# A change to a kernel

A Trainium2 kernel in raw Bass. Each change is traced through the code before it is run; then its result is given, and at the end why.

## The kernel

This version passes the check below. Parts that the changes do not touch are left out, as marked.

~~~python
from contextlib import ExitStack
import concourse.bass as bass
from concourse import mybir
F32 = mybir.dt.float32
I32 = mybir.dt.int32
BF16 = mybir.dt.bfloat16
U32 = mybir.dt.uint32
F32R = mybir.dt.float32r
ALU = mybir.AluOpType
ACT = mybir.ActivationFunctionType
AX = mybir.AxisListType
P = 128
BIG = 1.0e30
EPS = 1e-5
SLOPE = 0.2
def build(nc, x, src, dst, gW, att_src, att_dst, g_bias, gW_res, ln1_g, ln1_b, ln2_g, ln2_b,
          f_w1, f_b1, f_w2, f_b2, Wr, br, ln_g, ln_b, W1, b1, W2, b2, out):
    N, D = x.shape
    HEADS, HD = att_src.shape
    HID = f_w1.shape[1]
    E = Wr.shape[1]
    KC = D // P
    MC = HID // P
    NT = -(-N // P)
    NB = -(-NT // 4)
    EB = 256
    NEB = dst.shape[0] // EB
    WIN = NT + 1
    GS = 8
    NG = -(-(NEB + NT - 1) // GS)
    NSTEP = NG * GS
    NK = -(-NSTEP // P)
    GT = 2 * GS
    HC = HD + 1
    AGG = HEADS * HC
    ROW = AGG + HEADS
    WROW = ROW + HEADS
# ... lines 38 to 40 left out
    CAP = -(-N // SLOT) * SLOT + SLOT
    XROW = D + 1 + E
    NGB = 4
    ctx = ExitStack()
    with ctx:
        pe, dve, act, pool, sp = nc.tensor, nc.vector, nc.scalar, nc.gpsimd, nc.sync
        def sem(name):
            return ctx.enter_context(nc.semaphore(name))
        def dram(name, shape, dt=F32):
            return nc.dram_tensor(name, shape, dt, kind="Internal").ap()
# ... lines 51 to 59 left out
        def rows_of(b):
            return slice(4 * b * P, (4 * b + tiles_of(b)) * P)
        node_table = dram("node_table", [NT * P, ROW])
# ... lines 63 to 68 stand in the diff
        WSZ = KC * HID
        PIECE = 512
        NPIECE = 2 * WSZ // PIECE
        split_w = dram("split_w", [E, 2, 2, P, WSZ])
        bank = [ctx.enter_context(nc.psum_tensor(f"bank{i}", [P, 512], F32)) for i in range(8)]
        def keep(name, shape, dt=F32):
# ... lines 75 to 82 stand in the diff
                     for i in range(2)]
        filled = keep("filled", [P, E])
        wr_sb = keep("wr_sb", [P, KC, E])
# ... lines 86 to 92 left out
        win_mem = keep("win_mem", [P, WIN * WROW])
        win = cut(win_mem, 0, WIN, WROW)
# ... lines 95 to 111 stand in the diff
        o += 2 * KC * 512
        res_st = [part(o + i * 4 * D, 4, D) for i in range(2)]
# ... lines 114 to 118 left out
        att = part(o, 2, D)
        att_tmp = part(o + 2 * D, D)
# ... lines 121 to 130 stand in the diff
        first_w = part(PB0 + 400, NEB)
        iota_b = part(PB0 + 800, 400).bitcast(I32)
        le = part(PB0 + 1200, NEB)
        rows_i = part(PB0 + 1600, NK, EB).bitcast(I32)
# ... lines 135 to 162 stand in the diff
        piece_hi, piece_lo = ([sb1(f"piece_{n}{i}", [P, PIECE], F32R) for i in range(2)] for n in ("hi", "lo"))
        early.close()
        middle = ExitStack()
        def sb2(name, shape, dt=F32):
            return middle.enter_context(nc.sbuf_tensor(name, shape, dt))
# ... lines 168 to 201 left out
        def sb3(name, shape, dt=F32):
            return late.enter_context(nc.sbuf_tensor(name, shape, dt))
# ... lines 204 to 230 left out
        pool_const, dve_const, dve_step, act_step, pool_step = (
            sem(n) for n in ("pool_const", "dve_const", "dve_step", "act_step", "pool_step"))
        x_loaded = [sem(f"x_loaded{i}") for i in range(3)]
        win_set = sem("win_set")
# ... lines 235 to 237 left out
        h_made, h_kept, r_made, res_added = sem("h_made"), sem("h_kept"), sem("r_made"), sem("res_added")
# ... lines 239 to 242 left out
        rows_gathered, new_ready, last_ready = sem("rows_gathered"), sem("new_ready"), sem("last_ready")
        steps_stored = sem("steps_stored")
# ... lines 245 to 260 stand in the diff
        def nodes_sp():
# ... lines 262 to 298 left out
        def step(ins):
            ins.then_inc(dve_step, 1)
            dve_steps[0] += 1
            return dve_steps[0]
        def stats_of(srcs, which):
            stats, mv, _ = norm_bufs[which]
# ... lines 305 to 312 left out
        def normalize(j, to, xt, which):
            _, mv, rstd = norm_bufs[which]
            return dve.tensor_scalar(to, xt, mv[:, j, 0:1], rstd[:, j:j + 1], ALU.subtract, ALU.mult)
        def inverse_root(n, which):
            _, mv, rstd = norm_bufs[which]
            return pool.tensor_tensor(rstd[:, 0:n], mv[:, 0:n, 1], neg_half[:, 0:n], ALU.pow)
# ... lines 319 to 327 stand in the diff
                    t = step(dve.tensor_tensor(att_tmp, Wc[:, k, 0:D], att[:, s, :], ALU.mult))
# ... lines 329 to 379 left out
        def nodes_pool():
            pool.memset(ident[:, :], 0.0).then_inc(pool_const, 1)
            pool.memset(ones[:, :], 1.0).then_inc(pool_const, 1)
            pool.memset(neg_half[:, :], -0.5).then_inc(pool_const, 1)
            pool.wait_ge(pool_const, 1)
            pool.affine_select(out=ident[:, :], in_=ident[:, :], compare_op=ALU.not_equal,
# ... lines 386 to 391 stand in the diff
                    for s in range(2):
# ... lines 393 to 395 left out
        def nodes_pe():
            for i in range(NB + 2):
# ... lines 398 to 417 left out
                        ins.then_inc(r_made, 1)
# ... lines 419 to 425 stand in the diff
                        if i - 1 in COLS:
                            pe.wait_ge(cols_copied, 2 * NK * (COLS.index(i - 1) + 1) - 1 + k)
# ... lines 428 to 431 left out
        def nodes_act():
            for i in range(NB + 2):
# ... lines 434 to 443 left out
                if 1 <= i <= NB:
# ... lines 445 to 449 left out
                    for k in range(KC):
                        act.wait_ge(x_turned, KC * b + k + 1)
                        act.activation(xnT[b % 2][:, k, 0:n * P], bank[k][:, 0:n * P], ACT.Identity,
                                       scale=g1[:, 0, k:k + 1], bias=g1[:, 1, k:k + 1]).then_inc(xnT_ready, 1)
# ... lines 454 to 456 left out
        def prep_sp(i):
# ... lines 458 to 460 left out
            if i == 2:
                with nc.allow_non_contiguous_dma(reason="one element per step"):
                    sp.wait_ge(steps_located, 2)
# ... lines 464 to 470 stand in the diff
                sp.wait_ge(last_ready, 1)
                sp.dma_start(step_last.rearrange("(c p) e -> p c e", p=P), rows_n).then_inc(steps_stored, 16)
        def prep_pool(i):
            if i == 0:
                pool.iota(iota_b[0:1, 0:NEB], pattern=[[1, NEB]], base=0, channel_multiplier=0).then_inc(pool_const, 1)
                pool.iota(kcol[:, :], pattern=[[P, NK]], base=0, channel_multiplier=1).then_inc(pool_const, 1)
            if i == 4:
                pool.wait_ge(steps_located, 1)
                for c in range(NK):
                    at = bass.IndirectOffsetOnAxis(ap=tk_i[:, c:c + 1], axis=0)
                    pool.indirect_dma_start(rows_i[:, c, :], None, dst_rows, at).then_inc(rows_gathered, 16)
                    pool.indirect_dma_start(rows_s[:, c, :].bitcast(I32), None, src_rows, at).then_inc(rows_gathered, 16)
# ... lines 483 to 489 stand in the diff
                    pe.wait_ge(last_ready, 1)
                else:
                    pe.wait_ge(src_as_float, 1)
                for q in range(NK * 2):
# ... lines 494 to 498 left out
                    else:
                        pe.wait_ge(cols_copied, 2 * NK * COLS.index(i) + q - 1)
                    source = {6: src_f[:, c, j * P:(j + 1) * P], 7: rows_d[:, c, 1 + j * P:1 + (j + 1) * P],
                              9: rows_n[:, c, j * P:(j + 1) * P]}[i]
                    pe.transpose(bank[bk][:, 0:P], source, ident[:, :]).then_inc(cols_turned, 1)
# ... lines 504 to 510 stand in the diff
                dve.wait_ge(dve_step, t)
                t = step(dve.memset(first_w[0:1, 0:1], 0.0))
                dve.wait_ge(dve_step, t)
                dve.tensor_tensor(first_w[0:1, :], first_w[0:1, :], iota_b[0:1, 0:NEB], ALU.add).then_inc(firsts_ready, 1)
# ... lines 515 to 537 left out
            if i == 3:
                wr = win_row[:, :].rearrange("o (g k) -> o g k", k=GS)
                dve.wait_ge(prep_loaded, 32)
# ... lines 541 to 546 stand in the diff
                    t = step(dve.tensor_tensor(win_word[:, :], win_word[:, :], win_delta[:, :, k], ALU.bitwise_or))
                    dve.wait_ge(dve_step, t)
            if i == 5:
                dve.wait_ge(rows_gathered, 16 * 2 * NK)
                t = step(dve.memset(rows_d[:, :, :], -1.0e6))
                dve.wait_ge(dve_step, t)
                for c in range(NK):
# ... lines 554 to 559 stand in the diff
                dve.tensor_scalar(rows_n, rows_n, -BIG, None, ALU.mult).then_inc(new_ready, 1)
            if i in COLS:
                target = {6: src_col, 7: dst_col, 9: last_col}[i]
                for q in range(NK * 2):
                    c, j, bk = q // 2, q % 2, q % 2
# ... lines 565 to 583 stand in the diff
            return range(N_PIECES * g // (NG - 2), N_PIECES * (g + 1) // (NG - 2)) if 0 <= g < NG - 2 else range(0)
# ... lines 585 to 587 left out
        def load_piece(i):
            e, which, q = piece_at(i)
            columns = (HID, D)[which]
            whole, part = (1, columns // PIECE) if columns >= PIECE else (PIECE // columns, 1)
            at, width = q // part * whole, min(columns, PIECE)
            if i >= 2:
                sp.wait_ge(piece_low, i - 1)
            sp.dma_start(piece_full[i % 2][:, :].rearrange("p (k c) -> p k c", k=whole),
                         W_pieces[which][e][:, at:at + whole, q % part * width:(q % part + 1) * width]).then_inc(piece_loaded[i % 2], 16)
        def store_piece(i):
            e, which, q = piece_at(i)
            sp.wait_ge(piece_high, i + 1)
# ... lines 600 to 620 stand in the diff
            pool.wait_ge(residual_written[0], 16 * ((NB + 1) // 2))
            pool.wait_ge(residual_written[1], 16 * (NB // 2))
            pool.wait_ge(h_kept, NT)
# ... lines 624 to 631 left out
        def edges_sp():
# ... lines 633 to 635 left out
            with nc.allow_non_contiguous_dma(reason="small vectors, one element per partition"):
# ... lines 637 to 639 left out
                for e in range(E):
# ... lines 641 to 866 stand in the diff
                        dve.wait_ge(cand_turned, n)
# ... lines 868 to 897 stand in the diff
        x1_written = [sem(f"x1_written{i}") for i in range(2)]
# ... lines 899 to 1162 left out
            def v(ins):
                dve.wait_ge(dve_step, step(ins))
# ... lines 1165 to 1342 left out
        def experts_sp():
# ... lines 1344 to 1347 left out
            sp.dma_start(sums[NT * P:, :].rearrange("(p i) c -> p i c", i=2), filling[:, :, 0:D]).then_inc(filled_sp, 16)
            sp.dma_start(expert_rows[E * CAP:, :].rearrange("(p i) c -> p i c", i=2), filling).then_inc(filled_sp, 16)
# ... lines 1350 to 1356 stand in the diff
                row[j] = sp.value_load(slot_i[0:1, 1, j:j + 1], min_val=0, max_val=E * CAP)
# ... lines 1358 to 1397 left out
            def v(ins):
                dve.wait_ge(dve_step, step(ins))
# ... lines 1400 to 1610 left out
~~~

## The check

Each version is built for the chip and then run in the instruction-level simulator with its race detector on. The run must end, and the outputs must be finite and agree with the reference within bounds. A version can fail by a data race, a semaphore race, a deadlock, NaN or inf, wrong values, a read of memory that it has not written, or a refusal by the build. The simulator fills memory that was never written with NaN and refuses most reads of bytes that still belong to an earlier tile. The race detector takes semaphore waits and drains, with what follows from them, as order. Queue order serves between TensorE's matmuls and transposes, except in the row-tile case below; on another engine it does not order a compute instruction's write after an earlier compute instruction's read, whatever the distance. It also counts as data races, when nothing orders them, two engines on one PSUM bank and 32-partition quadrant, reads included; two matmuls from different row tiles of one tiling mode into one bank and quadrant; and two Pool instructions in which different Q7 cores both read or both write the same 16 partitions, the cores being counted from each operand's start partition. A wait on an engine's compute instruction covers its earlier compute instructions. Most reads of SBUF or PSUM bytes last written under another tensor's name are refused, padding included.

## Change 1, to the kernel above

~~~diff
--- before.py
+++ after.py
@@ -63,6 +63,8 @@
         residual = dram("residual", [NT * P, D])
         step_new = dram("step_new", [NK * P, EB])
         step_last = dram("step_last", [NK * P, EB])
+        step_dst = dram("step_dst", [NK * P, EB], BF16)
+        step_same = dram("step_same", [NG, HEADS, GS])
         sums = dram("sums", [NT * P + SLOT, D])
         expert_rows = dram("expert_rows", [E * CAP + SLOT, XROW])
         step_win = dram("step_win", [NK * P, 1], I32)
@@ -75,8 +77,6 @@
             return ctx.enter_context(nc.sbuf_tensor(name, shape, dt))
         ident = keep("ident", [P, P])
         iota_row = keep("iota_row", [P, P])
-        iota16 = keep("iota16", [P, P], BF16)
-        ident16 = keep("ident16", [P, P], BF16)
         ones = keep("ones", [P, P])
         neg_half = keep("neg_half", [P, 8])
         norm_bufs = [[keep(f"{name}{i}", shape) for name, shape in (("stats", [P, 4, 6]), ("mv", [P, 4, 2]), ("rstd", [P, 4]))]
@@ -95,17 +95,18 @@
         early = ExitStack()
         def sb1(name, shape, dt=F32):
             return early.enter_context(nc.sbuf_tensor(name, shape, dt))
+        NOH = 3
         OH0 = NGB * GT * ROW
-        OT0 = OH0 + 2 * GT * P
-        edge_mem = sb1("edge_mem", [P, OT0 + 2 * GT * P])
+        OT0 = OH0 + NOH * GT * P
+        DR0 = OT0 + 2 * GT * P
+        END = DR0 + GT * P
+        edge_mem = sb1("edge_mem", [P, END])
         def part(offset, *shape):
             return cut(edge_mem, offset, *shape)
-        def half_part(offset):
-            return part(offset, GT * P // 2).bitcast(BF16).rearrange("p (t n) -> p t n", n=P)
         gath = [part(i * GT * ROW, GT, ROW) for i in range(NGB)]
-        onehot = [part(OH0 + i * GT * P, GT, P) for i in range(2)]
-        onehot16 = [half_part(OT0 + i * GT * P // 2) for i in range(2)]
-        onehot_t = [half_part(OT0 + (2 + i) * GT * P // 2) for i in range(2)]
+        onehot = [part(OH0 + i * GT * P, GT, P) for i in range(NOH)]
+        onehot_t = [part(OT0 + i * GT * P, GT * P) for i in range(2)]
+        dst_row = [part(DR0 + i * GT * P // 2, GT * P // 2).bitcast(BF16) for i in range(2)]
         xs = [part(i * 4 * D, 4, D) for i in range(3)]
         o = 12 * D
         xnT = [part(o + i * KC * 512, KC, 512) for i in range(2)]
@@ -121,10 +122,10 @@
         bias_b = part(o + 3 * D, D)
         src_col = sb1("src_col", [P, NK * P, 2], I32)
         dst_col = sb1("dst_col", [P, NK * P, 2])
-        last_col = sb1("last_col", [P, NK * P, 2])
-        win_row = sb1("win_row", [1, NSTEP], I32)
-        win_delta = sb1("win_delta", [1, NG, GS], I32)
+        last_col = sb1("last_col", [P, NK * P, 2], BF16)
         win_word = sb1("win_word", [1, NG], I32)
+        node_id = sb1("node_id", [P, 1])
+        node_id_i = sb1("node_id_i", [P, 1], I32)
         g1 = sb1("g1", [P, 2, KC])
         PB0 = OH0
         first = part(PB0, NEB).bitcast(I32)
@@ -135,28 +136,30 @@
         rows_s = part(PB0 + 1600 + NK * EB, NK, EB)
         rows_d = part(PB0 + 1600 + 2 * NK * EB, NK, EB + 2)
         rows_n = part(PB0 + 1600 + 3 * NK * EB + 16, NK, EB)
-        assert PB0 + 1600 + 4 * NK * EB + 16 <= OT0 + 2 * GT * P
+        rows_16 = part(PB0 + 1600 + 4 * NK * EB + 16, NK * EB // 2).bitcast(BF16).rearrange("p (c e) -> p c e", e=EB)
+        o = PB0 + 1600 + 4 * NK * EB + 16 + NK * EB // 2
+        win_row, win_delta = part(o, NSTEP)[0:1, :].bitcast(I32), part(o + NSTEP, NG, GS)[0:1, :, :].bitcast(I32)
+        same_row = part(o + 2 * NSTEP, NG, GS)[0:1, :, :]
+        assert o + 3 * NSTEP <= END - P
         src_f = rows_i[:, :, :].bitcast(F32)
         count = sb1("count", [P, 4 * 5])
         kf, tf, wf = count[:, 0:NK], count[:, NK:2 * NK], count[:, 2 * NK:3 * NK]
         kcol = sb1("kcol", [P, NK], I32)
         tk_i = sb1("tk_i", [P, NK], I32)
         wk_i = sb1("wk_i", [P, NK], I32)
-        iota_i = part(OT0 + 2 * GT * P - P, P).bitcast(I32)
+        iota_i = part(END - P, P).bitcast(I32)
         seg_new = [sb1(f"seg_new{i}", [HEADS * GS, EB]) for i in range(2)]
         seg_last = [sb1(f"seg_last{i}", [HEADS * GS, EB]) for i in range(2)]
         seg_max = sb1("seg_max", [HEADS * GS, EB])
         asrc = sb1("asrc", [P, 2, GS, HEADS])
-        cand = sb1("cand", [P, 3, 2, GS, HEADS + 1], BF16)
-        cand_rest = sb1("cand_rest", [P, 2, GS, HEADS])
-        old = sb1("old", [P, GS, 2 * HEADS])
-        newm = sb1("newm", [P, GS, HEADS])
-        nodeval = sb1("nodeval", [P, GS, 2 * HEADS])
-        parts = sb1("parts", [P, 3, GS, 2 * HEADS], BF16)
-        rest = sb1("rest", [P, GS, 2 * HEADS])
-        shift0 = sb1("shift0", [P, GS, HEADS])
+        cand = sb1("cand", [P, 2, GS, HEADS + 1])
+        same = [sb1(f"same{i}", [P, HEADS * GS]) for i in range(2)]
         absent = sb1("absent", [P, GS])
-        scale = [sb1(f"scale{i}", [P, GS, HEADS]) for i in range(2)]
+        newm, topped, before, shift0 = (sb1(n, [P, HEADS * GS]) for n in ("newm", "topped", "before", "shift0"))
+        run = sb1("run", [P, 2, HEADS * GS + 1])
+        summit = sb1("summit", [P, 2, HEADS * GS])
+        nodeval = [sb1(f"nodeval{i}", [P, 2, HEADS, GS]) for i in range(2)]
+        scale = [sb1(f"scale{i}", [P, HEADS, GS]) for i in range(2)]
         score = sb1("score", [P, GT, HEADS])
         wgt = sb1("wgt", [P, GT, HEADS])
         piece_full = [sb1(f"piece_full{i}", [P, PIECE]) for i in range(2)]
@@ -245,16 +248,18 @@
         cols_turned, cols_copied, src_as_float = sem("cols_turned"), sem("cols_copied"), sem("src_as_float")
         gathered = [sem(f"gathered{i}") for i in range(NGB)]
         seg_loaded = [sem(f"seg_loaded{i}") for i in range(2)]
-        oh_ready, oh_turned, oht_ready, oh_wide = sem("oh_ready"), sem("oh_turned"), sem("oht_ready"), sem("oh_wide")
-        asrc_ready, asrc_turned = sem("asrc_ready"), sem("asrc_turned")
-        scanned, masked = sem("scanned"), sem("masked")
-        cand_turned, cand_high, cand_left, cand_middle, cand_split = (
-            sem(n) for n in ("cand_turned", "cand_high", "cand_left", "cand_middle", "cand_split"))
-        maxima_made, maxima_read = sem("maxima_made"), sem("maxima_read")
-        scale_taken, scale_ready, parts_ready = sem("scale_taken"), sem("scale_ready"), sem("parts_ready")
+        rows_spread = [sem(f"rows_spread{i}") for i in range(2)]
+        oh_ready, oht_ready, asrc_ready, asrc_turned = (
+            sem(n) for n in ("oh_ready", "oht_ready", "asrc_ready", "asrc_turned"))
+        scanned, masked, cand_turned, cand_ready = (sem(n) for n in ("scanned", "masked", "cand_turned", "cand_ready"))
+        maxima_made, maxima_read, maxima_kept, nodes_taken = (
+            sem(n) for n in ("maxima_made", "maxima_read", "maxima_kept", "nodes_taken"))
+        running_ready, nodeval_ready, scale_taken, scale_ready = (
+            sem(n) for n in ("running_ready", "nodeval_ready", "scale_taken", "scale_ready"))
         edge_vals, scored, weights_ready, weighted = sem("edge_vals"), sem("scored"), sem("weights_ready"), sem("weighted")
         summed, added = sem("summed"), sem("added")
-        edge_setup = sem("edge_setup")
+        edge_setup, same_ready, same_stored, dst_ready = (
+            sem(n) for n in ("edge_setup", "same_ready", "same_stored", "dst_ready"))
         piece_loaded, piece_stored = ([sem(f"{n}{i}") for i in range(2)] for n in ("piece_loaded", "piece_stored"))
         piece_high, piece_low = sem("piece_high"), sem("piece_low")
         n_const = 2 * KC + 5
@@ -319,9 +324,8 @@
         def nodes_dve():
             dve.wait_ge(pool_const, 5)
             dve.tensor_copy(iota_row[:, :], iota_i).then_inc(dve_const, 1)
-            dve.tensor_copy(iota16[:, :], iota_i).then_inc(dve_const, 1)
-            dve.wait_ge(pool_const, 7)
-            dve.tensor_copy(ident16[:, :], ident[:, :]).then_inc(dve_const, 1)
+            dve.wait_ge(pool_const, 8)
+            dve.tensor_copy(node_id[:, :], node_id_i[:, :]).then_inc(dve_const, 1)
             dve.wait_ge(const_loaded, 16 * n_const)
             for k in range(KC):
                 for s in range(2):
@@ -386,6 +390,7 @@
                                fill=1.0, base=0, pattern=[[-1, P]], channel_multiplier=1).then_inc(pool_const, 1)
             pool.iota(iota_i, pattern=[[1, P]], base=0, channel_multiplier=0).then_inc(pool_const, 1)
             pool.iota(fill_id[:, :], pattern=[[1, 2]], base=NT * P, channel_multiplier=2).then_inc(pool_const, 1)
+            pool.iota(node_id_i[:, :], pattern=[[0, 1]], base=0, channel_multiplier=1).then_inc(pool_const, 1)
             pool.iota(slot_number[:, :], pattern=[[1, NS]], base=0, channel_multiplier=0).then_inc(pool_const, 1)
             for i in range(NB + 2):
                 if 1 <= i <= NB:
@@ -419,7 +424,7 @@
                 if 1 <= i <= NB:
                     b = i - 1
                     pe.wait_ge(normed, b + 1)
-                    pe.wait_ge(pool_const, 7)
+                    pe.wait_ge(pool_const, 8)
                     for k in range(KC):
                         if b >= 1:
                             pe.wait_ge(xnT_ready, KC * (b - 1) + k + 1)
@@ -464,7 +469,14 @@
                     sp.dma_start(step_win.rearrange("(c p) o -> p (c o)", p=P), wk_i[:, :]).then_inc(win_stored, 16)
                     sp.wait_ge(win_stored, 16)
                     sp.dma_start(win_row[:, :], step_win[0:NSTEP, :].rearrange("k o -> o k")).then_inc(prep_loaded, 16)
+            if i == 3:
+                with nc.allow_non_contiguous_dma(reason="runs of eight flags, once for each head"):
+                    sp.wait_ge(same_ready, 1)
+                    for h in range(HEADS):
+                        sp.dma_start(step_same[:, h, :].unsqueeze(0), same_row).then_inc(same_stored, 16)
             if i == 5:
+                sp.wait_ge(dst_ready, 1)
+                sp.dma_start(step_dst.rearrange("(c p) e -> p c e", p=P), rows_16).then_inc(steps_stored, 16)
                 sp.wait_ge(new_ready, 1)
                 sp.dma_start(step_new.rearrange("(c p) e -> p c e", p=P), rows_n).then_inc(steps_stored, 16)
             if i == 8:
@@ -483,7 +495,7 @@
         def prep_pe(i):
             if i == 0:
                 pe.wait_ge(firsts_ready, 1)
-                pe.wait_ge(pool_const, 7)
+                pe.wait_ge(pool_const, 8)
                 pe.matmul(bank[7][:, 0:NEB], ones[0:1, :], first_w[0:1, :], start=True, stop=True).then_inc(firsts_spread, 1)
             if i in COLS:
                 if i == 9:
@@ -504,7 +516,7 @@
         def prep_dve(i):
             if i == 0:
                 dve.wait_ge(prep_loaded, 16)
-                dve.wait_ge(pool_const, 9)
+                dve.wait_ge(pool_const, 10)
                 t = step(dve.tensor_single_scalar(first[0:1, :], first[0:1, :], 7, ALU.arith_shift_right))
                 dve.wait_ge(dve_step, t)
                 t = step(dve.tensor_scalar(first_w[0:1, :], first[0:1, :], float(NT - 1), None, ALU.min))
@@ -541,6 +553,11 @@
                 t = step(dve.tensor_tensor(win_delta[:, :, 1:GS], wr[:, :, 1:GS], wr[:, :, 0:1].to_broadcast([1, NG, GS - 1]), ALU.subtract))
                 t = step(dve.tensor_copy(win_word[:, :], wr[:, :, 0]))
                 dve.wait_ge(dve_step, t)
+                t = step(dve.tensor_tensor(same_row[:, :, 1:GS], wr[:, :, 1:GS], wr[:, :, 0:GS - 1], ALU.not_equal))
+                dve.wait_ge(dve_step, t)
+                t = step(dve.memset(same_row[:, :, 0:1], 1.0))
+                dve.wait_ge(dve_step, t)
+                dve.tensor_scalar(same_row[:, :, :], same_row[:, :, :], -BIG, None, ALU.mult).then_inc(same_ready, 1)
                 for k in range(1, GS):
                     t = step(dve.tensor_single_scalar(win_delta[:, :, k], win_delta[:, :, k], 3 + 3 * k, ALU.logical_shift_left))
                     dve.wait_ge(dve_step, t)
@@ -554,6 +571,7 @@
                     t = step(dve.tensor_scalar(rows_d[:, c, 1:EB + 1], rows_i[:, c, :], kf[:, c:c + 1], None, ALU.subtract))
                 dve.wait_ge(dve_step, t)
                 dve.tensor_copy(src_f, rows_s.bitcast(I32)).then_inc(src_as_float, 1)
+                dve.tensor_copy(rows_16, rows_d[:, :, 1:EB + 1]).then_inc(dst_ready, 1)
                 for c in range(NK):
                     t = step(dve.tensor_tensor(rows_n[:, c, :], rows_d[:, c, 1:EB + 1], rows_d[:, c, 0:EB], ALU.not_equal))
                 dve.wait_ge(dve_step, t)
@@ -565,19 +583,15 @@
                     dve.wait_ge(cols_turned, 2 * NK * COLS.index(i) + q + 1)
                     dve.tensor_copy(target[:, c * P:(c + 1) * P, j], bank[bk][:, 0:P]).then_inc(cols_copied, 1)
             if i == 8:
-                dve.wait_ge(steps_stored, 16)
+                dve.wait_ge(steps_stored, 32)
                 for c in range(NK):
                     ins = dve.tensor_tensor(rows_n[:, c, :], rows_d[:, c, 1:EB + 1], rows_d[:, c, 2:EB + 2], ALU.not_equal)
                 ins.then_inc(last_ready, 1)
         b_asrc, b_cand, b_ms, b_edge = bank[0], bank[0], bank[1], bank[2]
+        SUM_BANK = (3, 4, 5, 6, 7)
         n_small = 1 + KC + 3 + 3 * E
         n_table = 16 * NB
         QUART = GT // 4
-        LATE = [(3 * QUART + k, 3 * QUART + k + 1) for k in range(QUART)]
-        PIECES_M = [(0, QUART), (QUART, 2 * QUART), (2 * QUART, 3 * QUART)] + LATE
-        NM = len(PIECES_M)
-        def piece_of(t):
-            return next(m for m, (a, z) in enumerate(PIECES_M) if a <= t < z)
         W_pieces = [w.rearrange("e (k p) c -> e p k c", p=P) for w in (W1, W2)]
         N_PIECES = E * NPIECE
         def pieces_of(g):
@@ -600,21 +614,21 @@
             sp.dma_start(split_w[e, which, 0, :, q * PIECE:(q + 1) * PIECE], piece_hi[i % 2][:, :].bitcast(F32)).then_inc(piece_stored[i % 2], 16)
             sp.wait_ge(piece_low, i + 1)
             sp.dma_start(split_w[e, which, 1, :, q * PIECE:(q + 1) * PIECE], piece_lo[i % 2][:, :].bitcast(F32)).then_inc(piece_stored[i % 2], 16)
-        def pieces_stored(eng, upto):
-            for i in range(2):
-                if (upto + 1 - i) // 2 > 0:
-                    eng.wait_ge(piece_stored[i], 32 * ((upto + 1 - i) // 2))
         def high_piece(i):
             act.wait_ge(piece_loaded[i % 2], 16 * (i // 2 + 1))
             if i >= 2:
                 act.wait_ge(piece_stored[i % 2], 32 * (i // 2))
-                act.wait_ge(piece_low, i - 1)
             act.copy(piece_hi[i % 2][:, :], piece_full[i % 2][:, :]).then_inc(piece_high, 1)
         def low_piece(i):
             dve.wait_ge(piece_high, i + 1)
-            if i >= 2:
-                dve.wait_ge(piece_stored[i % 2], 32 * (i // 2))
             low(dve, piece_lo[i % 2][:, :], piece_full[i % 2][:, :], piece_hi[i % 2][:, :]).then_inc(piece_low, 1)
+        def window(eng, words, g, k):
+            if g not in words:
+                words[g] = eng.value_load(win_word[0:1, g:g + 1], min_val=0, max_val=(1 << 27) - 1)
+            w = words[g] & 63
+            if k:
+                w = w + ((words[g] >> (3 + 3 * k)) & 7)
+            return nc.s_assert_within(w, 0, WIN - 1, skip_runtime_bounds_check_because="a step's window is at most WIN - 1")
         def edges_pool():
             pool.wait_ge(table_written, n_table)
             pool.wait_ge(cols_copied, 2 * NK * 3)
@@ -641,226 +655,201 @@
                     sp.dma_start(epar[:, e, 0:KC], ln_g[e, :].rearrange("(k p) -> p k", p=P)).then_inc(small_loaded, 16)
                     sp.dma_start(epar[:, e, KC:2 * KC], ln_b[e, :].rearrange("(k p) -> p k", p=P)).then_inc(small_loaded, 16)
                     sp.dma_start(epar[:, e, 2 * KC:], b1[e, :].rearrange("(m p) -> p m", p=P)).then_inc(small_loaded, 16)
-            sp.wait_ge(steps_stored, 32)
+            sp.wait_ge(steps_stored, 48)
+            sp.wait_ge(same_stored, 16 * HEADS)
             load_piece(0)
             load_piece(1)
             for g in range(NG):
-                for i in pieces_of(g - 1):
+                for i in pieces_of(g - 2):
                     store_piece(i)
                     if i + 2 < N_PIECES:
                         load_piece(i + 2)
                 if g >= 2:
                     sp.wait_ge(masked, g - 1)
+                    sp.wait_ge(nodeval_ready, g - 1)
+                    sp.wait_ge(oht_ready, g - 1)
                 r = slice(g * GS, (g + 1) * GS)
+                sp.dma_start(dst_row[g % 2], step_dst[r, :].rearrange("k e -> (k e)").unsqueeze(0).to_broadcast([P, GS * EB])).then_inc(rows_spread[g % 2], 16)
+                sp.dma_start(same[g % 2][:, :], step_same[g, :, :].rearrange("h k -> (h k)").unsqueeze(0).to_broadcast([P, HEADS * GS])).then_inc(rows_spread[g % 2], 16)
                 sp.dma_start(seg_new[g % 2][:, :], step_new[r, :].unsqueeze(1).to_broadcast([GS, HEADS, EB])).then_inc(seg_loaded[g % 2], 16)
                 sp.dma_start(seg_last[g % 2][:, :], step_last[r, :].unsqueeze(1).to_broadcast([GS, HEADS, EB])).then_inc(seg_loaded[g % 2], 16)
         def edges_act():
+            words, steps = {}, [0]
+            def step(ins):
+                ins.then_inc(act_step, 1)
+                steps[0] += 1
+                act.wait_ge(act_step, steps[0])
+            def one_hot(n):
+                if n >= NOH:
+                    act.wait_ge(summed, GS * (n - NOH) + GS)
+                for t in range(GT):
+                    k = n * GS + t // 2
+                    ins = act.activation(onehot[n % NOH][:, t, :], iota_row[:, :], ACT.Abs, scale=-1.0, bias=dst_col[:, k, t % 2:t % 2 + 1])
+                step(ins)
+                act.activation(onehot[n % NOH], onehot[n % NOH], ACT.Relu, scale=-1.0, bias=ones[:, 0:1]).then_inc(oh_ready, 1)
+            def one_hot_turned(n):
+                act.wait_ge(rows_spread[n % 2], 32 * (n // 2 + 1))
+                if n >= 2:
+                    act.wait_ge(edge_vals, n - 1)
+                step(act.activation(onehot_t[n % 2], dst_row[n % 2], ACT.Abs, scale=-1.0, bias=node_id[:, :]))
+                act.activation(onehot_t[n % 2], onehot_t[n % 2], ACT.Relu, scale=-1.0, bias=ones[:, 0:1]).then_inc(oht_ready, 1)
+            def keep_maxima(g):
+                act.wait_ge(running_ready, g + 1)
+                for k in range(GS):
+                    act.copy(win[:, window(act, words, g, k), AGG:ROW],
+                             run[:, 0, 1:].rearrange("p (h k) -> p h k", k=GS)[:, :, k]).then_inc(maxima_kept, 1)
+                    act.wait_ge(maxima_kept, GS * g + k + 1)
+            def take_nodes(n):
+                if n >= 2:
+                    act.wait_ge(edge_vals, n - 1)
+                    act.wait_ge(scale_taken, n - 1)
+                for k in range(GS):
+                    ins = act.copy(nodeval[n % 2][:, :, :, k], win[:, window(act, words, n, k), AGG:WROW].rearrange("p (s h) -> p s h", s=2))
+                ins.then_inc(nodes_taken, 1)
             act.wait_ge(cols_copied, 2 * NK * 3)
-            act.wait_ge(new_ready, 1)
-            act.wait_ge(steps_stored, 32)
+            act.wait_ge(h_kept, NT)
+            act.wait_ge(win_set, 3)
+            act.wait_ge(dve_const, 2)
+            act.wait_ge(steps_stored, 48)
             for g in range(-1, NG + 1):
                 n = g + 1
                 if n < NG:
-                    o16 = onehot16[n % 2]
-                    if n >= 2:
-                        act.wait_ge(maxima_made, n - 1)
-                        act.wait_ge(oh_wide, n - 1)
-                    for t in range(GT):
-                        k = n * GS + t // 2
-                        ins = act.activation(o16[:, t, :], iota16[:, :], ACT.Abs, scale=-1.0, bias=dst_col[:, k, t % 2:t % 2 + 1])
-                    ins.then_inc(act_step, 1)
-                    act.wait_ge(act_step, n + 1)
-                    act.activation(o16, o16, ACT.Relu, scale=-1.0, bias=ones[:, 0:1]).then_inc(oh_ready, 1)
-                    if n >= 2:
-                        act.wait_ge(edge_vals, n - 1)
-                    for q in range(2):
-                        act.wait_ge(oh_turned, 2 * n + q + 1)
-                        act.copy(onehot_t[n % 2][:, q * GT // 2:(q + 1) * GT // 2, :],
-                                 bank[3 + q][:, :].bitcast(BF16).rearrange("p (t n) -> p t n", n=P)).then_inc(oht_ready, 1)
-                    for i in pieces_of(n):
-                        high_piece(i)
                     gb = gath[n % NGB].rearrange("p (k j) c -> p k j c", j=2)
                     act.wait_ge(gathered[n % NGB], 16 * GT * (n // NGB + 1))
                     if n >= 1:
                         act.wait_ge(asrc_turned, n)
                     act.copy(asrc[:, :, :, :], gb[:, :, :, AGG:ROW].rearrange("p k j h -> p j k h")).then_inc(asrc_ready, 1)
+                    one_hot(n)
+                    if n >= 1:
+                        act.wait_ge(maxima_made, n)
+                    act.copy(cand[:, :, :, HEADS:HEADS + 1], last_col[:, n * GS:(n + 1) * GS, :].rearrange("p k j -> p j k").unsqueeze(3))
+                    act.wait_ge(cand_turned, n + 1)
+                    act.copy(cand[:, :, :, 0:HEADS], b_cand[:, EB:EB + P].rearrange("p (j k h) -> p j k h", j=2, k=GS)).then_inc(cand_ready, 1)
+                if 0 <= g < NG:
+                    act.wait_ge(scored, g + 1)
+                    if g >= 1:
+                        act.wait_ge(weighted, 4 * g)
+                    act.activation(wgt[:, :, :], score[:, :, :], ACT.Exp).then_inc(weights_ready, 1)
+                    keep_maxima(g)
+                if n < NG:
+                    take_nodes(n)
                 if 0 <= g < NG:
                     act.wait_ge(scale_taken, g + 1)
                     act.activation(scale[g % 2][:, :, :], scale[g % 2][:, :, :], ACT.Exp).then_inc(scale_ready, 1)
                 if n < NG:
-                    values = b_cand[:, EB:EB + P].rearrange("p (j k h) -> p j k h", j=2, k=GS)
-                    if n >= 1:
-                        act.wait_ge(maxima_made, n)
-                    act.copy(cand[:, 0, :, :, HEADS:HEADS + 1],
-                             last_col[:, n * GS:(n + 1) * GS, :].rearrange("p k j -> p j k").unsqueeze(3))
-                    act.wait_ge(cand_turned, n + 1)
-                    act.copy(cand[:, 0, :, :, 0:HEADS], values).then_inc(cand_high, 1)
-                if 0 <= g < NG:
-                    act.wait_ge(scored, g + 1)
-                    if g >= 1:
-                        act.wait_ge(weighted, NM * g)
-                    act.activation(wgt[:, :, :], score[:, :, :], ACT.Exp).then_inc(weights_ready, 1)
-                if n < NG:
-                    act.wait_ge(cand_left, n + 1)
-                    act.copy(cand[:, 1, :, :, 0:HEADS], cand_rest[:, :, :, :]).then_inc(cand_middle, 1)
-                if 0 <= g < NG:
-                    act.wait_ge(oh_ready, g + 1)
-                    if g >= 2:
-                        act.wait_ge(summed, GS * (g - 2) + GS)
-                    act.copy(onehot[g % 2], onehot16[g % 2]).then_inc(oh_wide, 1)
+                    for i in pieces_of(n):
+                        high_piece(i)
+                    one_hot_turned(n)
         def edges_pe():
             pe.wait_ge(edge_setup, 1)
             pe.wait_ge(cols_copied, 2 * NK * 3)
             pe.wait_ge(res_added, NT)
             pe.wait_ge(h_kept, NT)
             pe.wait_ge(xnT_ready, KC * NB)
-            pe.wait_ge(dve_const, 3)
             for g in range(-1, NG + 1):
                 n = g + 1
-                if g >= 1:
-                    for k in range(GS):
-                        sum_step(g - 1, k)
                 if n < NG:
-                    o16 = onehot16[n % 2]
-                    pe.wait_ge(oh_ready, n + 1)
-                    for q in range(2):
-                        if n >= 1:
-                            pe.wait_ge(oht_ready, 2 * (n - 1) + q + 1)
-                        turned = bank[3 + q][:, :].bitcast(BF16)
-                        for j in range(GT // 2):
-                            ins = pe.transpose(turned[:, j * P:(j + 1) * P], o16[:, q * GT // 2 + j, :], ident16[:, :])
-                        ins.then_inc(oh_turned, 1)
                     pe.wait_ge(asrc_ready, n + 1)
                     if n >= 1:
-                        pe.wait_ge(cand_left, n)
+                        pe.wait_ge(scanned, n)
+                        pe.wait_ge(cand_ready, n)
                     for j in range(2):
                         ins = pe.transpose(b_asrc[0:HEADS * GS, j * P:(j + 1) * P], asrc[:, j, :, :].rearrange("p k h -> p (k h)"), ident[:, :])
                     ins.then_inc(asrc_turned, 1)
+                if g >= 1:
+                    for k in range(GS // 2):
+                        sum_step(g - 1, k)
                 if 0 <= g < NG:
-                    pe.wait_ge(parts_ready, g + 1)
-                    pe.wait_ge(oht_ready, 2 * g + 2)
+                    pe.wait_ge(nodeval_ready, g + 1)
+                    pe.wait_ge(oht_ready, g + 1)
                     if g >= 1:
                         pe.wait_ge(scored, g)
                     for t in range(GT):
-                        for i in range(3):
-                            ins = pe.matmul(b_edge[:, t * 16:(t + 1) * 16], onehot_t[g % 2][:, t, :], parts[:, i, t // 2, :],
-                                            start=(i == 0), stop=(i == 2))
+                        ins = pe.matmul(b_edge[:, t * 16:(t + 1) * 16], onehot_t[g % 2][:, t * P:(t + 1) * P],
+                                        nodeval[g % 2][:, :, :, t // 2], start=True, stop=True)
                     ins.then_inc(edge_vals, 1)
                 if n < NG:
                     pe.wait_ge(masked, n + 1)
                     for j in range(2):
                         ins = pe.transpose(b_cand[:, EB + j * 64:EB + (j + 1) * 64], seg_max[:, j * P:(j + 1) * P], ident[0:64, 0:64])
                     ins.then_inc(cand_turned, 1)
-                    pe.wait_ge(cand_split, n + 1)
+                if g >= 1:
+                    for k in range(GS // 2, GS):
+                        sum_step(g - 1, k)
+                if n < NG:
+                    pe.wait_ge(oh_ready, n + 1)
+                    pe.wait_ge(cand_ready, n + 1)
                     if n >= 1:
                         pe.wait_ge(maxima_read, n)
                     for k in range(GS):
                         for j in range(2):
-                            for i in range(3):
-                                ins = pe.matmul(b_ms[:, k * 9:(k + 1) * 9], o16[:, 2 * k + j, :], cand[:, i, j, k, :],
-                                                start=(i == j == 0), stop=(j == 1 and i == 2))
+                            ins = pe.matmul(b_ms[:, k * 9:(k + 1) * 9], onehot[n % NOH][:, 2 * k + j, :], cand[:, j, k, :],
+                                            start=(j == 0), stop=(j == 1))
                     ins.then_inc(maxima_made, 1)
         def sum_step(g, k):
             at = g * GS + k
-            pe.wait_ge(weighted, NM * g + piece_of(2 * k + 1) + 1)
-            pe.wait_ge(oh_wide, g + 1)
-            if at >= 3:
-                pe.wait_ge(added, at - 2)
+            pe.wait_ge(weighted, 4 * g + (2 * k + 1) // QUART + 1)
+            pe.wait_ge(oh_ready, g + 1)
+            if at >= len(SUM_BANK):
+                pe.wait_ge(added, at - len(SUM_BANK) + 1)
             for j in range(2):
-                ins = pe.matmul(bank[5 + at % 3][:, 0:AGG], onehot[g % 2][:, 2 * k + j, :], gath[g % NGB][:, 2 * k + j, 0:AGG],
-                                start=(j == 0), stop=(j == 1))
+                ins = pe.matmul(bank[SUM_BANK[at % len(SUM_BANK)]][:, 0:AGG], onehot[g % NOH][:, 2 * k + j, :],
+                                gath[g % NGB][:, 2 * k + j, 0:AGG], start=(j == 0), stop=(j == 1))
             ins.then_inc(summed, 1)
         def edges_dve():
             words = {}
-            def window(g, k):
-                if g not in words:
-                    words[g] = dve.value_load(win_word[0:1, g:g + 1], min_val=0, max_val=(1 << 27) - 1)
-                w = words[g] & 63
-                if k:
-                    w = w + ((words[g] >> (3 + 3 * k)) & 7)
-                return nc.s_assert_within(w, 0, WIN - 1, skip_runtime_bounds_check_because="a step's window is at most WIN - 1")
+            def v(ins):
+                dve.wait_ge(dve_step, step(ins))
             def node_chain(g):
-                ms = b_ms[:, 0:9 * GS].rearrange("p (k c) -> p k c", c=9)
-                window(g, 0)
+                ms = b_ms[:, 0:9 * GS].rearrange("p (k c) -> p c k", c=9)
+                nv = nodeval[g % 2]
+                nv_max, nv_dst = (nv[:, s, :, :].rearrange("p h k -> p (h k)") for s in range(2))
                 dve.wait_ge(maxima_made, g + 1)
-                t = step(dve.tensor_scalar(absent[:, :], ms[:, :, HEADS], BIG, -BIG, ALU.mult, ALU.add))
-                dve.wait_ge(dve_step, t)
-                dve.tensor_tensor(newm[:, :, :], ms[:, :, 0:HEADS], absent[:, :].unsqueeze(2).to_broadcast([P, GS, HEADS]), ALU.add).then_inc(maxima_read, 1)
+                v(dve.tensor_scalar(absent[:, :], ms[:, HEADS, :], BIG, -BIG, ALU.mult, ALU.add))
+                dve.tensor_tensor(newm[:, :].rearrange("p (h k) -> p h k", k=GS), ms[:, 0:HEADS, :],
+                                  absent[:, :].unsqueeze(1).to_broadcast([P, HEADS, GS]), ALU.add).then_inc(maxima_read, 1)
                 dve.wait_ge(maxima_read, g + 1)
-                for k in range(GS):
-                    w = window(g, k)
-                    if k:
-                        dve.wait_ge(dve_step, t)
-                    t = step(dve.tensor_copy(old[:, k, :], win[:, w, AGG:WROW]))
-                    yield
-                    dve.wait_ge(dve_step, t)
-                    t = step(dve.tensor_tensor(win[:, w, AGG:ROW], win[:, w, AGG:ROW], newm[:, k, :], ALU.max))
-                    yield
-                dve.wait_ge(dve_step, t)
+                dve.wait_ge(nodes_taken, g + 1)
+                v(dve.tensor_tensor(topped[:, :], newm[:, :], nv_max, ALU.max))
+                dve.wait_ge(rows_spread[g % 2], 32 * (g // 2 + 1))
                 if g >= 1:
-                    dve.wait_ge(edge_vals, g)
-                step(dve.tensor_tensor(newm[:, :, :], newm[:, :, :], old[:, :, 0:HEADS], ALU.max))
-                t = step(dve.tensor_copy(nodeval[:, :, 0:HEADS], old[:, :, HEADS:2 * HEADS]))
-                yield
-                dve.wait_ge(dve_step, t)
-                for m in (newm[:, :, :], old[:, :, 0:HEADS]):
-                    t = step(dve.tensor_tensor(m, m, nodeval[:, :, 0:HEADS], ALU.add))
-                yield
-                dve.wait_ge(dve_step, t)
-                step(dve.scalar_tensor_tensor(nodeval[:, :, HEADS:2 * HEADS], newm[:, :, :], SLOPE, newm[:, :, :], ALU.mult, ALU.max))
-                t = step(dve.scalar_tensor_tensor(shift0[:, :, :], old[:, :, 0:HEADS], SLOPE, old[:, :, 0:HEADS], ALU.mult, ALU.max))
-                yield
-                dve.wait_ge(dve_step, t)
-                t = step(dve.tensor_copy(parts[:, 0, :, :], nodeval[:, :, :]))
+                    dve.wait_ge(maxima_kept, GS * g)
+                dve.tensor_tensor_scan(run[:, 0, 1:], same[g % 2][:, :], topped[:, :], -BIG, ALU.add, ALU.max).then_inc(running_ready, 1)
+                dve.wait_ge(running_ready, g + 1)
+                v(dve.tensor_tensor(before[:, :], run[:, 0, 0:HEADS * GS], same[g % 2][:, :], ALU.add))
+                v(dve.tensor_tensor(run[:, 1, 1:], before[:, :], nv_max, ALU.max))
+                v(dve.tensor_tensor(summit[:, :, :], run[:, :, 1:], nv_dst.unsqueeze(1).to_broadcast([P, 2, HEADS * GS]), ALU.add))
+                dve.scalar_tensor_tensor(nv_max, summit[:, 0, :], SLOPE, summit[:, 0, :], ALU.mult, ALU.max).then_inc(nodeval_ready, 1)
+                v(dve.scalar_tensor_tensor(shift0[:, :], summit[:, 1, :], SLOPE, summit[:, 1, :], ALU.mult, ALU.max))
+                dve.wait_ge(nodeval_ready, g + 1)
                 if g >= 2:
                     dve.wait_ge(added, GS * (g - 2) + GS)
-                dve.tensor_tensor(scale[g % 2][:, :, :], shift0[:, :, :], nodeval[:, :, HEADS:2 * HEADS], ALU.subtract).then_inc(scale_taken, 1)
-                yield
-                dve.wait_ge(dve_step, t)
-                t = step(dve.tensor_tensor(rest[:, :, :], nodeval[:, :, :], parts[:, 0, :, :], ALU.subtract))
-                yield
-                dve.wait_ge(dve_step, t)
-                t = step(dve.tensor_copy(parts[:, 1, :, :], rest[:, :, :]))
-                yield
-                dve.wait_ge(dve_step, t)
-                dve.tensor_tensor(parts[:, 2, :, :], rest[:, :, :], parts[:, 1, :, :], ALU.subtract).then_inc(parts_ready, 1)
+                dve.tensor_tensor(scale[g % 2][:, :, :].rearrange("p h k -> p (h k)"), shift0[:, :], nv_max, ALU.subtract).then_inc(scale_taken, 1)
+            def scale_and_add(p, k):
+                at = p * GS + k
+                acc = win[:, window(dve, words, p, k), 0:AGG]
+                acc_h = acc.rearrange("p (h c) -> p h c", c=HC)
+                dve.wait_ge(scale_ready, p + 1)
+                if at:
+                    dve.wait_ge(added, at)
+                v(dve.tensor_tensor(acc_h, acc_h, scale[p % 2][:, :, k].unsqueeze(2).to_broadcast([P, HEADS, HC]), ALU.mult))
+                dve.wait_ge(summed, at + 1)
+                dve.tensor_tensor(acc, acc, bank[SUM_BANK[at % len(SUM_BANK)]][:, 0:AGG], ALU.add).then_inc(added, 1)
             def messages(g, m):
-                first_, end = PIECES_M[m]
-                r = slice(first_, end)
+                r = slice(m * QUART, (m + 1) * QUART)
                 rows_ = gath[g % NGB][:, r, 0:AGG].rearrange("p t (h c) -> p t h c", c=HC)
                 dve.wait_ge(weights_ready, g + 1)
-                dve.tensor_tensor(rows_, rows_, wgt[:, r, :].unsqueeze(3).to_broadcast([P, end - first_, HEADS, HC]), ALU.mult).then_inc(weighted, 1)
-            dve.memset(cand[:, 1:3, :, :, HEADS:HEADS + 1], 0.0).then_inc(edge_setup, 1)
+                dve.tensor_tensor(rows_, rows_, wgt[:, r, :].unsqueeze(3).to_broadcast([P, QUART, HEADS, HC]), ALU.mult).then_inc(weighted, 1)
+            dve.memset(run[:, 0, 0:1], -BIG).then_inc(edge_setup, 1)
             dve.wait_ge(table_written, n_table)
-            dve.wait_ge(steps_stored, 32)
+            dve.wait_ge(steps_stored, 48)
+            dve.wait_ge(edge_setup, 1)
             dve.wait_ge(dve_step, dve_steps[0])
             for g in range(-1, NG + 1):
                 n = g + 1
-                if g >= 0:
-                    small = node_chain(g) if g < NG else iter(())
-                    next(small, None)
-                    for k in range(GS if g >= 1 else 0):
-                        p, at = g - 1, (g - 1) * GS + k
-                        if k < QUART:
-                            messages(p, 3 + k)
-                            next(small, None)
-                        w = window(p, k)
-                        acc = win[:, w, 0:AGG]
-                        acc_h = acc.rearrange("p (h c) -> p h c", c=HC)
-                        dve.wait_ge(scale_ready, p + 1)
-                        if at:
-                            dve.wait_ge(added, at)
-                        t_scaled = step(dve.tensor_tensor(acc_h, acc_h, scale[p % 2][:, k, :].unsqueeze(2).to_broadcast([P, HEADS, HC]), ALU.mult))
-                        next(small, None)
-                        dve.wait_ge(dve_step, t_scaled)
-                        dve.wait_ge(summed, at + 1)
-                        dve.tensor_tensor(acc, acc, bank[5 + at % 3][:, 0:AGG], ALU.add).then_inc(added, 1)
-                        next(small, None)
-                    for _ in small:
-                        pass
+                if 0 <= g < NG:
+                    node_chain(g)
                 if n < NG:
-                    for i in pieces_of(n):
-                        low_piece(i)
                     dve.wait_ge(asrc_turned, n + 1)
                     dve.wait_ge(seg_loaded[n % 2], 32 * (n // 2 + 1))
                     if n >= 1:
@@ -868,30 +857,28 @@
                     dve.tensor_tensor_scan(seg_max[:, :], seg_new[n % 2][:, :], b_asrc[0:HEADS * GS, 0:EB], -BIG, ALU.add, ALU.max).then_inc(scanned, 1)
                     dve.wait_ge(scanned, n + 1)
                     dve.tensor_tensor(seg_max[:, :], seg_max[:, :], seg_last[n % 2][:, :], ALU.mult).then_inc(masked, 1)
+                if g >= 1:
+                    for k in range(GS // 2):
+                        scale_and_add(g - 1, k)
+                if n < NG:
+                    for i in pieces_of(n - 1):
+                        low_piece(i)
                 if 0 <= g < NG:
-                    gb = gath[g % NGB]
                     ev = b_edge[:, 0:16 * GT].rearrange("p (t c) -> p t c", c=16)
                     dve.wait_ge(edge_vals, g + 1)
                     dve.wait_ge(gathered[g % NGB], 16 * GT * (g // NGB + 1))
                     if g >= 1:
                         dve.wait_ge(weights_ready, g)
-                    t = step(dve.tensor_tensor(score[:, :, :], gb[:, :, AGG:ROW], ev[:, :, 0:HEADS], ALU.add))
-                    dve.wait_ge(dve_step, t)
-                    t = step(dve.scalar_tensor_tensor(score[:, :, :], score[:, :, :], SLOPE, score[:, :, :], ALU.mult, ALU.max))
-                    dve.wait_ge(dve_step, t)
-                    dve.tensor_tensor(score[:, :, :], score[:, :, :], ev[:, :, HEADS:16], ALU.subtract).then_inc(scored, 1)
-                if n < NG:
-                    values = b_cand[:, EB:EB + P].rearrange("p (j k h) -> p j k h", j=2, k=GS)
-                    dve.wait_ge(cand_high, n + 1)
-                    dve.tensor_tensor(cand_rest[:, :, :, :], values, cand[:, 0, :, :, 0:HEADS], ALU.subtract).then_inc(cand_left, 1)
+                    v(dve.tensor_tensor(score[:, :, :], gath[g % NGB][:, :, AGG:ROW], ev[:, :, HEADS:16], ALU.add))
+                    v(dve.scalar_tensor_tensor(score[:, :, :], score[:, :, :], SLOPE, score[:, :, :], ALU.mult, ALU.max))
+                    v(dve.tensor_tensor(score[:, :, :], score[:, :, :], ev[:, :, 0:HEADS], ALU.subtract))
+                    dve.tensor_scalar(score[:, :, :], score[:, :, :], 0.0, None, ALU.min).then_inc(scored, 1)
+                if g >= 1:
+                    for k in range(GS // 2, GS):
+                        scale_and_add(g - 1, k)
                 if 0 <= g < NG:
-                    messages(g, 0)
-                if n < NG:
-                    dve.wait_ge(cand_middle, n + 1)
-                    dve.tensor_tensor(cand[:, 2, :, :, 0:HEADS], cand_rest[:, :, :, :], cand[:, 1, :, :, 0:HEADS], ALU.subtract).then_inc(cand_split, 1)
-                if 0 <= g < NG:
-                    messages(g, 1)
-                    messages(g, 2)
+                    for m in range(4):
+                        messages(g, m)
         layer_weights, layer_vectors = sem("layer_weights"), sem("layer_vectors")
         fw_high, fw_low, layer_pool, layer_dve = sem("fw_high"), sem("fw_low"), sem("layer_pool"), sem("layer_dve")
         layer_in = [sem(f"layer_in{i}") for i in range(2)]
@@ -1350,7 +1337,8 @@
             for e in range(1, E, 2):
                 at = sp.value_load(fill_at[0:1, e:e + 1], min_val=0, max_val=E * CAP)
                 sp.dma_start(expert_rows[bass.ds(at, SLOT), :].rearrange("(p i) c -> p i c", i=2), filling).then_inc(filled_sp, 16)
-            pieces_stored(sp, N_PIECES)
+            for i in range(2):
+                sp.wait_ge(piece_stored[i], 32 * ((N_PIECES + 1 - i) // 2))
             expert, row, changed = {}, {}, {}
             def pick(j):
                 expert[j] = sp.value_load(slot_i[0:1, 0, j:j + 1], min_val=0, max_val=E - 1)
~~~

### Trace

1. Hunks in order.
- DRAM: adds `step_dst` (bf16) and `step_same`.
- Drops `iota16`, `ident16`.
- `edge_mem`: three fp32 `onehot`, two fp32 `onehot_t`, bf16 `dst_row`.
- `last_col` becomes bf16; adds `node_id`, `node_id_i`.
- `rows_16`, `win_row`, `win_delta`, `same_row` are cut from `edge_mem`; `cand`, `run`, `summit`, `same`, `nodeval[2]` are new or reshaped.
- New semaphores: `rows_spread`, `cand_ready`, `maxima_kept`, `nodes_taken`, `running_ready`, `nodeval_ready`, `same_ready`, `same_stored`, `dst_ready`.
- `nodes_dve`, `nodes_pool`, `nodes_pe`, `prep_pe`, `prep_dve`: one more iota; `pool_const` 7→8, 9→10.
- `prep_sp`, `prep_dve`: build and store `same_row`, `rows_16`; `steps_stored` 16→32.
- `SUM_BANK` is banks 3 to 7; two waits leave `high_piece` and `low_piece`; `window` is shared.
- `edges_sp`, `edges_act`, `edges_pe`, `edges_dve` are rewritten; `pieces_stored` is inlined.

2. `pool_const`. `nodes_pool` increments for three memsets, `affine_select`, and four iotas: 8. `prep_pool(0)` adds 2: 10. `node_id_i` is the seventh increment and `dve.wait_ge(pool_const, 8)` lies past it. Counts agree.

3. `steps_stored`. It is raised by `step_dst`, `step_new`, `step_last`: 48. Can 32 be met by the wrong pair? `step_last` waits on `last_ready`, which follows `dve.wait_ge(steps_stored, 32)`, so only the first two stores fill 32. `rows_16` is read only after `sp.wait_ge(dst_ready, 1)`.

4. `dst_row` overlaps the end of `edge_mem`, where `iota_i` sits. Its loads follow `steps_stored` 48, which follows DVE instructions later than the `iota_i` copy. `same_row` and `win_row` lie in the range of `onehot` and `onehot_t`. `edges_act` waits `cols_copied` (late DVE work), which covers the `win_row` reads. Does anything order the `step_same` DMA reads of `same_row` against ScalarE's `onehot` and `onehot_t` writes? `edges_act` has no `same_stored` wait. The offset is `PB0+1600+4.5·NK·256+16+2·NSTEP`, above 2048 past `OH0` for any NK ≥ 1, so it is not in `onehot[0]`. Later buffers are written at n ≥ 1 or in `one_hot_turned`, after `rows_spread` waits, and those DMAs follow `sp.wait_ge(same_stored, 16 * HEADS)`. That wait closes it.

5. Pieces. `high_piece(i)` waits `piece_stored[i%2] ≥ 32·(i//2)`; the low store waits `piece_low ≥ i-1` for piece i-2, so the dropped `piece_low` wait is implied. `low_piece(i)` waits `piece_high ≥ i+1`, which follows that same `piece_stored` wait. ScalarE runs `pieces_of(n)` in trip n-1, DVE runs the low halves in trip n, SP stores them at g = n+2. With more than two pieces in one group, `high_piece(i+2)` needs piece i stored. That store needs `low_piece(i)` from DVE's trip n, which needs `maxima_made ≥ n+1` and `nodes_taken ≥ n+1`, both produced before ScalarE's pieces in trip n-1. DVE's trip n also scans group n+1 before `low_piece`, needing `asrc_turned ≥ n+2`, hence ScalarE's `asrc` copy in trip n, which lies behind `high_piece(i+2)`. So three pieces in a group deadlock. The reuse also crosses groups: with two per group, `high_piece(2)` (n=1, trip 0) needs piece 0 stored, thus `low_piece(0)` in DVE's trip 0, which needs `asrc` for n=1, copied at the head of ScalarE's trip 0. That part is satisfied. SP stores at g=2 before waiting on `masked`, after issuing group 1's loads. No cycle at two per group. Sizes are not printed. `win_word` keeps the window in 6 bits, so NT ≤ 63, and `NEB` fits 400; the number per group, `N_PIECES/(NG-2)`, cannot be formed from the printed lines. This stays open as a risk.

6. PSUM bank 0 (`b_asrc`, `b_cand`). PE's `asrc` transpose n waits `scanned ≥ n` and `cand_ready ≥ n`. The candidate transpose waits `masked ≥ n+1`, after the scan. ScalarE reads after `cand_turned ≥ n+1`; the next DVE scan needs `asrc_turned`, behind `cand_ready`. Three engines are serialized.

7. Bank 1: PE waits `maxima_read ≥ n`. Bank 2: PE waits `scored ≥ g`; each matmul has `start=True` on its own 16 columns, and a start clears bits only. Sum banks: step `at` reuses the bank of `at-5` after `added ≥ at-4`. PE trip g does steps 0 to 3 of g-1 (needing adds from DVE's trip g-1), and steps 5 to 7 need adds of steps 0 to 2, which DVE issues after `masked` in trip g. PE's `masked` wait precedes them. No cycle.

8. Cycle through `keep_maxima`. ScalarE trip g waits `scored ≥ g+1` after `cand_turned ≥ n+1`. PE gives `edge_vals` g before `cand_turned` n; it needs `nodeval_ready ≥ g+1` (DVE `node_chain(g)`, needing `maxima_made`, `nodes_taken`, `maxima_kept ≥ 8g`, all from trip g-1) and `oht_ready ≥ g+1` (end of trip g-1). `scale_and_add(g-1)` needs `scale_ready ≥ g`, from trip g-1. `weighted ≥ 4g` comes from DVE's trip g-1. All resolve.

9. `win` maxima on ScalarE. `keep_maxima(g)` writes `win[:, w, AGG:ROW]` after `take_nodes(g)` read it; `running_ready ≥ g+1` follows `nodes_taken ≥ g+1`. `take_nodes(n)` follows the wait on `maxima_kept`. DVE touches `win[:, w, 0:AGG]` at a register offset; the columns are disjoint from `AGG:WROW`. ScalarE's `value_load` of `win_word` follows `cols_copied`.

10. DVE reuse in `node_chain`. `nv_max` is overwritten after `v(summit)`, which covers the earlier reads. `run[:,0]` is rewritten after `maxima_kept ≥ 8g` and later `dve_step` waits. `summit` is rewritten at g+1 after `v(shift0)`. `shift0` is read by the `scale_taken` instruction and rewritten after later `v` waits. `same[g%2]` reloads after `nodeval_ready ≥ g-1`; `dst_row` after `oht_ready ≥ g-1`. `run[:,1,0]` is never read.

11. `cand` flag copy has no increment, but `cand_ready` on the next copy covers it; its rewrite waits `maxima_made ≥ n`. `onehot[n%3]` is rewritten after `summed ≥ 8(n-3)+8`, which PE issues after the maxima matmuls of n-3. `nodeval` is rewritten after `edge_vals` and `scale_taken ≥ n-1`. `rows_spread` is waited at full multiples of 32, and the next pair is issued only after both consumers have passed.

12. Values. `same` is `-BIG` where the window changes and at k=0, so the scan restarts per head and per window. Within a run, `before` gives the earlier running maximum, and `run[:,1]` is the old maximum. A window that continues into the next group is read after `keep_maxima`. `nodeval` holds maxima first, and `ev[:, :, 0:HEADS]` is subtracted while `HEADS:16` is added: consistent. `-BIG-BIG` is finite. In bf16, integers 0 to 127 are exact and larger magnitudes do not round into that range. The one-hot matmuls are fp32, as the sum matmuls already were.

13. Space. `edge_mem` grows by 4096 fp32, 16 KiB per partition, against a few KiB released (`last_col`, `iota16`, `parts`); the total cannot be formed. The `nodeval[..., t//2]` operand has uniform stride 8 over 16 elements.

14. Weighing. No printed line gives a certain fault. The open risks are the piece count per group (deadlock above two) and SBUF space. The riskiest new access is ScalarE's write of `win[:, w, AGG:ROW]`, closed by `act.wait_ge(running_ready, g + 1)` and `act.wait_ge(maxima_kept, ...)`. The forecast is a pass.

Verdict before the run: it passes the check (chance of passing: 57 in 100).

### Result

The version passed the check. It also gave the right result on a Trainium2 chip.

## Why change 1 passed

A near version failed with a data race:

~~~text
RaceCondition: Single-core race (core 0)
WRITE(win_mem) without proper synchronization with prior op WRITE(win_mem) which is Activation instruction #177, but this WRITE is only synchronized with Activation instructions through #172.
Prior Instruction I-9761 : ACT TensorCopy wait:S[running_ready]>=1 out=[dt.float32@win_mem_set:R[Activation_tmp_9620][[14000, 128], [1, 8]]] in=[dt.float32@run_set+1:[[130, 128], [8, 8]]] 
Current Instruction I-9762 : ACT TensorCopy out=[dt.float32@win_mem_set:R[Activation_tmp_9635][[14000, 128], [1, 8]]] in=[dt.float32@run_set+2:[[130, 128], [8, 8]]] 
Prior Instruction Traceback:
  File 
~~~

From that version to this one:

~~~diff
--- before.py
+++ after.py
@@ -697,7 +697,7 @@
                 act.wait_ge(running_ready, g + 1)
                 for k in range(GS):
-                    ins = act.copy(win[:, window(act, words, g, k), AGG:ROW], run[:, 0, 1:].rearrange("p (h k) -> p h k", k=GS)[:, :, k])
-                ins.then_inc(maxima_kept, 1)
-                act.wait_ge(maxima_kept, g + 1)
+                    act.copy(win[:, window(act, words, g, k), AGG:ROW],
+                             run[:, 0, 1:].rearrange("p (h k) -> p h k", k=GS)[:, :, k]).then_inc(maxima_kept, 1)
+                    act.wait_ge(maxima_kept, GS * g + k + 1)
             def take_nodes(n):
                 if n >= 2:
@@ -814,5 +814,5 @@
                 dve.wait_ge(rows_spread[g % 2], 32 * (g // 2 + 1))
                 if g >= 1:
-                    dve.wait_ge(maxima_kept, g)
+                    dve.wait_ge(maxima_kept, GS * g)
                 dve.tensor_tensor_scan(run[:, 0, 1:], same[g % 2][:, :], topped[:, :], -BIG, ALU.add, ALU.max).then_inc(running_ready, 1)
                 dve.wait_ge(running_ready, g + 1)
~~~

The tightest place is `keep_maxima`. ScalarE issues eight copies per group into `win[:, window(act, words, g, k), AGG:ROW]`, at offsets held in registers. Consecutive steps can share a window; `same_row` marks exactly that by comparing `wr[:, :, 1:GS]` with `wr[:, :, 0:GS - 1]`. Two copies then write the same 8 columns, and the later one, whose running maximum is at least as large, must land last.

The line that holds it is `act.wait_ge(maxima_kept, GS * g + k + 1)` after each copy. The near version incremented only on the last copy and waited once, for `g + 1`. Its message names the pair: I-9761 reads `run_set+1` and I-9762 reads `run_set+2`, the copies for k = 0 and k = 1 of group 0, both writing `win_mem`, the second with no wait.

The rule comes from the message and the check's text: two ScalarE writes of the same bytes need a semaphore wait or an explicit drain between them, and queue order does not count. With eight increments per group, `node_chain` waits `maxima_kept ≥ GS * g` before rewriting `run[:, 0, 1:]`. The near version on a chip: not run.

The trace in hindsight. Steps 9 and 14 decided it: step 14 named the writes to `win[:, w, AGG:ROW]` as the riskiest access, and both cited the `maxima_kept` wait. They tested it against `take_nodes` and DVE's `win[:, w, 0:AGG]`, and never tested copy against copy, the pair that the near version raced on.

Step 5: "needs `maxima_made ≥ n+1` and `nodes_taken ≥ n+1`, both produced before ScalarE's pieces" holds in that neither depends on those pieces. DVE's trip g runs `pieces_of(n - 1)` with `n = g + 1`, so the pieces of group g get their low halves in the trip running `node_chain(g)`, which waits for g + 1.

Step 7: "steps 5 to 7 need adds of steps 0 to 2" holds; step 4 went unlisted.

Steps 5 and 13 rested on unprinted sizes. The pass settles the piece count and SBUF space.

To carry over. When a loop on ScalarE writes through register-held offsets that can repeat, check each write against the previous trip's write for a semaphore wait or an explicit drain, and recount every other wait on that semaphore once it increments per trip.
